# A change to a kernel

A Trainium2 kernel in raw Bass. Each change is traced through the code before it is run; then its result is given, and at the end why.

## The inputs

The reference program's inputs, by name, type and shape:

~~~text
x: float32 [128, 64, 128]
ctx_1024: float32 [128, 64, 128]
cond_1024: float32 [128, 128]
L0_xcond_Wq: float32 [128, 128]
L0_xcond_bq: float32 [128]
L0_xcond_Wkv: float32 [128, 256]
L0_xcond_bkv: float32 [256]
L0_xcond_Wp: float32 [128, 128]
L0_xcond_bp: float32 [128]
L0_xcond_Wss_q: float32 [128, 256]
L0_xcond_bss_q: float32 [256]
L0_xcond_Wss_kv: float32 [128, 256]
L0_xcond_bss_kv: float32 [256]
~~~

## The kernel

This version passes the check below. Parts that the changes do not touch are left out, as marked.

~~~python
import concourse.bass as bass
from concourse import mybir
from contextlib import ExitStack
def cross_attention_kernel(
    nc: bass.Bass,
    x: bass.AP,
    ctx_in: bass.AP,
    cond: bass.AP,
    Wq: bass.AP,
    bq: bass.AP,
    Wkv: bass.AP,
    bkv: bass.AP,
# ... lines 13 to 19 left out
):
# ... lines 21 to 25 left out
    B, L, H = x.shape
    NH = 16
    DH = H // NH
    EPS = 1e-5
    SCALE = float(DH) ** -0.5
    P = 128
    HP = NH // 2
    R = 2 * DH
    NP = 4
    GB = 2 * NP
    COLS = GB * L
    GROUPS = B // GB
    Q_TERMS = [0, 0, 0, 1, 1, 2]
    K_TERMS = [0, 1, 2, 0, 1, 0]
    TERMS = len(Q_TERMS)
    SROWS = TERMS * R
    AROWS = SROWS + 4
    NEWTON = 3
    LINKS = 4 + 3 * NEWTON
    MAGIC = 0x5F3759DF
    RING = 3
    LAG = 3
    VC = 32
    x_g = x.rearrange("(g n b) s h -> g (b s) n h", n=NP, b=2)
    c_g = ctx_in.rearrange("(g n b) s h -> g (b s) n h", n=NP, b=2)
    o_g = out.rearrange("(g n b) s h -> g (b s) n h", n=NP, b=2)
    ctx = ExitStack()
    with ctx:
# ... lines 54 to 57 left out
        wq = sb("wq", [P, H])
        wkv = sb("wkv", [P, 2 * H])
        wp = sb("wp", [P, H])
        wq_r = sb("wq_r", [P, H])
        wk_r = sb("wk_r", [P, H])
        wss = sb("wss", [P, 2, 2 * H])
        row_bss = sb("row_bss", [1, 2, 2 * H])
        row_bq = sb("row_bq", [1, H])
        row_bkv = sb("row_bkv", [1, 2 * H])
        row_bq_r = sb("row_bq_r", [1, H])
        row_bk_r = sb("row_bk_r", [1, H])
        bp_all = sb("bp_all", [P, H])
        ones_row = sb("ones_row", [1, P])
        ident = sb("ident", [P, P])
        ident_b = sb("ident_b", [P, P], bf16)
        head_ones = sb("head_ones", [2 * 64, GB, 2, L], bf16)
        cnd = sb("cnd", [P, H])
        sig = sb("sig", [P, H])
        sil = sb("sil", [P, H])
        silT = sb("silT", [P, B])
        ada = sb("ada", [P, 4, B])
        fb = sb("fb", [P, 3, B])
        X = sb("X", [P, RING, NP, H])
        C = sb("C", [P, RING, NP, H])
        XB = sb("XB", [P, RING, NP, H])
# ... lines 83 to 88 left out
        XN = sb("XN", [P, 2 * NP, H])
        xT = sb("xT", [P, COLS])
        cT = sb("cT", [P, COLS])
        qk = sb("qk", [P, 2, COLS])
        qk_res = sb("qk_res", [P, 2, COLS])
        parts = sb("parts", [P, 2, 3, COLS], bf16)
        kspread = sb("kspread", [P, 3, GB, 2, L], bf16)
        QS = [sb(f"QS{i}", [P, HP, COLS], bf16) for i in range(RING)]
        KS = [sb(f"KS{i}", [P, HP, GB, 2 * L], bf16) for i in range(RING)]
        VB = [sb(f"VB{i}", [P, GB, HP, VC]) for i in range(RING)]
        nmax = sb("nmax", [P, 2, HP, NP])
        nmax_b = sb("nmax_b", [P, 2, 2 * HP * NP], bf16)
        nmaxT = sb("nmaxT", [P, P], bf16)
        E = sb("E", [P, 2, COLS])
        U = sb("U", [P, 2, COLS])
        rden = sb("rden", [P, 2, NP * 4, 2])
        ON = sb("ON", [P, NP, 2, 4, 2, DH])
        OT = sb("OT", [P, COLS])
        Y = sb("Y", [P, NP, H])
        def bank(name):
# ... lines 109 to 116 stand in the diff
        ident_zero = sem("ident_zero")
        ident_ready = sem("ident_ready")
        ones_ready = sem("ones_ready")
        zeros_ready = sem("zeros_ready")
        kones_in = sem("kones_in")
# ... lines 122 to 124 left out
        silT_done = sem("silT_done")
        silT_ready = sem("silT_ready")
# ... lines 127 to 130 left out
        x_in, c_in, y_out, m_in = sem("x_in"), sem("c_in"), sem("y_out"), sem("m_in")
        q_in = [sem(f"q_in{i}") for i in range(3)]
        k_in = [sem(f"k_in{i}") for i in range(3)]
        bstat_ready, meanvar_ready = [sem("bstat_ready0"), sem("bstat_ready1")], sem("meanvar_ready")
        root = [sem(f"root{i}") for i in range(LINKS)]
        xn_ready, cn_ready, xb_ready = sem("xn_ready"), sem("cn_ready"), sem("xb_ready")
        s_done = [sem(f"s_done{j}") for j in range(HP)]
        max_done = [sem(f"max_done{j}") for j in range(HP)]
        nmax_hi, nmax_lo = sem("nmax_hi"), sem("nmax_lo")
        mT_done, mT_ready = sem("mT_done"), sem("mT_ready")
        xT_done, cT_done = sem("xT_done"), sem("cT_done")
        xT_ready, cT_ready = sem("xT_ready"), sem("cT_ready")
        q_done, k_done, v_done = sem("q_done"), sem("k_done"), sem("v_done")
        q_ready, k_ready, v_ready = sem("q_ready"), sem("k_ready"), sem("v_ready")
        hi_ready = [sem("q_hi"), sem("k_hi")]
        res_ready = [sem("q_res"), sem("k_res")]
        mid_ready = [sem("q_mid"), sem("k_mid")]
        lo_ready = [sem("q_lo"), sem("k_lo")]
        kspread_ready = [sem(f"kspread_ready{i}") for i in range(3)]
        st_done = [sem(f"st_done{j}") for j in range(HP)]
        exp_done = [sem(f"exp_done{j}") for j in range(HP)]
        pv_done = [sem(f"pv_done{j}") for j in range(HP)]
        u_ready = [sem("u_ready0"), sem("u_ready1")]
        ut_done = [sem("ut_done0"), sem("ut_done1")]
        rden_ready = [sem("rden_ready0"), sem("rden_ready1")]
        on_ready = [sem("on_ready0"), sem("on_ready1")]
# ... lines 157 to 171 stand in the diff
            return (t - 1, slot - LAG, 1) if slot >= LAG else (t - 2, slot - LAG + HP, 2)
        def valued(t, slot):
            return attended(t, slot - 1) if slot else (t - 2, HP - LAG - 1, 2)
        def by_batch(ap):
            return ap.rearrange("p (b s) -> p b s", b=GB)
        def per_batch(src, g):
            return src[:, bass.ds(g * GB, GB)].unsqueeze(2).to_broadcast([P, GB, L])
        def used_up(eng, i, part, t):
            if i == 0:
                eng.wait_ge(q_in[part], 16 * Q_TERMS.count(part) * (t + 1))
            else:
                eng.wait_ge(kspread_ready[part], t + 1)
        block = ctx.enter_context(nc.Block())
        @block.sync
        def _(sp):
            sp.dma_start(cnd[:, :], cond).then_inc(cond_in, 16)
            sp.dma_start(wss[:, 0, :], Wss_q).then_inc(w_in, 16)
            sp.dma_start(wss[:, 1, :], Wss_kv).then_inc(w_in, 16)
            sp.dma_start(row_bss[:, 0, :], bss_q.unsqueeze(0)).then_inc(w_in, 16)
            sp.dma_start(row_bss[:, 1, :], bss_kv.unsqueeze(0)).then_inc(w_in, 16)
            sp.dma_start(X[:, 0], x_g[0]).then_inc(x_in, 16)
            sp.dma_start(C[:, 0], c_g[0]).then_inc(c_in, 16)
            sp.dma_start(wq[:, :], Wq).then_inc(w_in, 16)
            sp.dma_start(wkv[:, :], Wkv).then_inc(w_in, 16)
            sp.dma_start(wp[:, :], Wp).then_inc(w_in, 16)
            sp.dma_start(row_bq[:, :], bq.unsqueeze(0)).then_inc(w_in, 16)
            sp.dma_start(row_bkv[:, :], bkv.unsqueeze(0)).then_inc(w_in, 16)
            sp.dma_start(bp_all[:, :], bp.partition_broadcast(P)).then_inc(w_in, 16)
            sp.wait_ge(ones_ready, 2)
            for i in range(RING):
# ... lines 202 to 225 stand in the diff
            sp.wait_ge(y_out, 16 * GROUPS)
            sp.wait_ge(kones_in, 16 * 4 * RING)
        @block.gpsimd
        def _(pool):
            nc.gpsimd.memset(ident[:, :], 0.0).then_inc(ident_zero, 1)
            nc.gpsimd.memset(ident_b[:, :], 0.0).then_inc(ident_zero, 1)
            pool.wait_ge(ident_zero, 2)
            for m in (ident, ident_b):
# ... lines 234 to 246 stand in the diff
                        nc.gpsimd.tensor_tensor(parts[:, i, 2, :], qk_res[:, i, :], parts[:, i, 1, :],
                                                ALU.subtract).then_inc(lo_ready[i], 1)
                    new = (ring + 1) % RING
                    if late:
                        pool.wait_ge(y_ready, t - 1)
                    nc.gpsimd.tensor_tensor(XB[:, new], X[:, new],
                                            bp_all[:, :].unsqueeze(1).to_broadcast([P, NP, H]),
                                            ALU.add).then_inc(xb_ready, 1)
            steps(pool, step)
        @block.scalar
        def _(act):
            act.wait_ge(cond_in, 16)
            nc.scalar.activation(sig[:, :], cnd[:, :], ACT.Exp, scale=-1.0).then_inc(cond_exp, 1)
            def normalise(g, ring, inputs, n0, ready):
                for n in range(NP):
                    ins = nc.scalar.activation(XN[:, n0 + n, :], inputs[:, ring, n, :], ACT.Identity,
                                               bias=shift[:, n0 + n:n0 + n + 1], scale=rstd[:, n0 + n:n0 + n + 1])
                ins.then_inc(ready, 1)
            def exp(g, j, prev):
                act.wait_ge(st_done[j], g + 1)
                if j >= 2:
                    act.wait_ge(pv_done[j - 2], g + 1)
                elif prev:
                    act.wait_ge(pv_done[j + 6], g)
                nc.scalar.activation(E[:, j % 2, :], T_ps[j % 2][:, :], ACT.Exp, scale=SCALE).then_inc(exp_done[j], 1)
            def unnormalised(g, half, prev):
# ... lines 273 to 289 stand in the diff
                        used_up(act, i, 0, t)
                    nc.scalar.activation(parts[:, i, 0, :], qk[:, i, :], ACT.Copy).then_inc(hi_ready[i], 1)
                def middle(i):
                    act.wait_ge(res_ready[i], t + 2)
                    if maxima:
                        used_up(act, i, 1, t)
                    nc.scalar.activation(parts[:, i, 1, :], qk_res[:, i, :], ACT.Copy).then_inc(mid_ready[i], 1)
                def exp_of_slot(slot):
# ... lines 298 to 342 stand in the diff
                            ins = nc.scalar.activation(
                                v_dst[64 * h2:64 * h2 + 64, :, b, :, h2 * DH:(h2 + 1) * DH],
# ... lines 345 to 361 stand in the diff
            nc.vector.memset(ones_row[:, :], 1.0).then_inc(ones_ready, 1)
            nc.vector.memset(head_ones[:, :, :, :].bitcast(fp32), 0.0).then_inc(cond_dve, 1)
            for v in VB:
                nc.vector.memset(v[:, :, :, :], 0.0).then_inc(cond_dve, 1)
            dve.wait_ge(cond_dve, 1 + RING)
            nc.vector.memset(head_ones[0:HP, :, 0, :], 1.0)
            nc.vector.memset(head_ones[64:64 + HP, :, 1, :], 1.0).then_inc(ones_ready, 1)
            for v in VB:
                nc.vector.memset(v[0:64, :, :, R:R + 1], 1.0)
                nc.vector.memset(v[64:128, :, :, R + 1:R + 2], 1.0).then_inc(cond_dve, 1)
            dve.wait_ge(cond_dve, 1 + 2 * RING)
            nc.vector.memset(kspread[:, :, :, :, :].bitcast(fp32), 0.0).then_inc(zeros_ready, 1)
            dve.wait_ge(w_in, 16 * N_W)
            for dst, src in ((wq_r, wq[:, :]), (wk_r, wkv[:, 0:H]), (row_bq_r, row_bq[:, :]),
                             (row_bk_r, row_bkv[:, 0:H])):
                ins = nc.vector.tensor_copy(dst[:, :].rearrange("i (r hp) -> i r hp", r=R),
                                            src.rearrange("i (hp r) -> i r hp", r=R))
            ins.then_inc(w_ready, 1)
            dve.wait_ge(cond_exp, 1)
            nc.vector.tensor_scalar(sig[:, :], sig[:, :], 1.0, None, ALU.add).then_inc(cond_dve, 1)
            dve.wait_ge(cond_dve, 2 + 2 * RING)
            nc.vector.reciprocal(sig[:, :], sig[:, :]).then_inc(cond_dve, 1)
# ... lines 384 to 396 stand in the diff
            def row_stats(g, ring, inputs, arrived, n0):
                dve.wait_ge(arrived, 16 * (g + 1))
                for n in range(NP):
                    ins = nc.vector.bn_stats(bstat[:, n0 + n, :], inputs[:, ring, n, :])
# ... lines 401 to 407 stand in the diff
                for n in range(2 * NP):
                    ins = nc.vector.bn_aggr(meanvar[:, n, :], bstat[:, n, :])
                ins.then_inc(meanvar_ready, 1)
            def root_link(g, i):
                i32 = mybir.dt.int32
                dve.wait_ge(meanvar_ready if i == 0 else root[i - 1], g + 1)
                if i == 0:
                    ins = nc.vector.tensor_scalar(var_eps[:, :], meanvar[:, :, 1], EPS, None, ALU.add)
                elif i == 1:
                    ins = nc.vector.tensor_scalar(newton[:, 0, :].bitcast(i32), var_eps[:, :].bitcast(i32), 1, None,
                                                  ALU.logical_shift_right)
                elif i == 2:
                    ins = nc.vector.tensor_scalar(rstd[:, :].bitcast(i32), newton[:, 0, :].bitcast(i32),
                                                  -1.0, float(MAGIC), ALU.mult, ALU.add)
                elif i == LINKS - 1:
                    ins = nc.vector.scalar_tensor_tensor(shift[:, :], meanvar[:, :, 0], -1.0, rstd[:, :],
                                                         ALU.mult, ALU.mult)
                elif i % 3 == 0:
                    ins = nc.vector.tensor_tensor(newton[:, 0, :], rstd[:, :], rstd[:, :], ALU.mult)
                elif i % 3 == 1:
                    ins = nc.vector.scalar_tensor_tensor(newton[:, 1, :], newton[:, 0, :], -0.5, var_eps[:, :],
                                                         ALU.mult, ALU.mult)
                else:
# ... lines 431 to 449 stand in the diff
                        dve.wait_ge(hi_ready[i], t + 1)
                        dve.wait_ge(res_ready[i], t + 1)
                    nc.vector.tensor_tensor(by_batch(qk[:, i, :]), by_batch(src[:, :]),
                                            per_batch(fb[:, i, :], t + 1), ALU.add).then_inc(ready, 1)
                def spread(part, ready):
# ... lines 455 to 460 stand in the diff
                    ins.then_inc(kspread_ready[part], 1)
                def maximum(j):
                    dve.wait_ge(s_done[j], t + 1)
                    if j == 0 and early:
                        dve.wait_ge(nmax_lo, t)
                    nc.vector.tensor_reduce(nmax[:, :, j, :].rearrange("p h n -> p n h"),
# ... lines 467 to 473 stand in the diff
                    if since(t, 3):
                        dve.wait_ge(ot_done, t - 2)
                    for h in range(2):
                        ins = nc.vector.tensor_tensor(
                            ON[:, :, half, :, h, :],
                            src[:, :, h * DH:(h + 1) * DH].rearrange("p (n j) d -> p n j d", n=NP),
# ... lines 480 to 549 stand in the diff
                        dve.wait_ge(mT_done, t)
                    flat = nmax[:, :, :, :].rearrange("p h j n -> p (h j n)")
                    nc.vector.tensor_copy(nmax_b[:, 0, :], flat).then_inc(nmax_hi, 1)
                    dve.wait_ge(nmax_hi, t + 1)
                    nc.vector.tensor_tensor(nmax_b[:, 1, :], flat, nmax_b[:, 0, :],
                                            ALU.subtract).then_inc(nmax_lo, 1)
                if late:
                    dve.wait_ge(yp_done, t - 1)
# ... lines 558 to 576 stand in the diff
            ins.then_inc(ada_done, 1)
            pe.wait_ge(ada_ready, 1)
# ... lines 579 to 585 stand in the diff
            pe.wait_ge(fb_ready, 1)
            def scores_k(g, ring, j, prev):
                if j >= 2:
                    pe.wait_ge(exp_done[j - 2], g + 1)
                elif prev:
                    pe.wait_ge(exp_done[j + 6], g)
                for b in range(GB):
                    ins = nc.tensor.matmul(T_ps[j % 2][:, b * L:(b + 1) * L], KS[ring][0:AROWS, j, b, :],
                                           QS[ring][0:AROWS, j, b * L:(b + 1) * L], start=True, stop=True)
# ... lines 595 to 608 stand in the diff
                    elif early:
                        pe.wait_ge(max_done[j + 6], t)
                    for b in range(2):
                        for n in range(NP):
                            c = (2 * n + b) * L
                            ins = nc.tensor.matmul(
                                S_ps[j % 2][64 * b:64 * b + 64, n * 2 * L:(n + 1) * 2 * L],
# ... lines 616 to 726 stand in the diff
_OUTS = [((128, 64, 128), 'float32')]
def kernel(**inputs):
# ... lines 729 to 745 left out
~~~

## The check

Each version is built for the chip and then run in the instruction-level simulator with its race detector on. The run must end, and the outputs must be finite and agree with the reference within bounds. A version can fail by a data race, a semaphore race, a deadlock, NaN or inf, wrong values, a read of memory that it has not written, or a refusal by the build. The simulator fills memory that was never written with NaN and refuses most reads of bytes that still belong to an earlier tile.

## Change 1, to the kernel above

~~~diff
--- before.py
+++ after.py
@@ -109,8 +109,10 @@
             return ctx.enter_context(nc.psum_tensor(name, [P, 512], fp32))
         S_ps = [bank("S0"), bank("S1")]
         T_ps = [bank("T0"), bank("T1")]
-        O_ps = [bank("O0"), bank("O1")]
-        M_ps = [bank("M0"), bank("M1")]
+        O_ps = bank("O")
+        A_ps = bank("bankA")
+        B_ps = bank("bankB")
+        C_ps = bank("bankC")
         w_in = sem("w_in")
         w_ready = sem("w_ready")
         cond_in = sem("cond_in")
@@ -157,15 +159,16 @@
         ot_done, ot_ready, yp_done, y_ready = sem("ot_done"), sem("ot_ready"), sem("yp_done"), sem("y_ready")
         N_W = 10
         def steps(eng, step):
-            first, last = 3, 3 + (GROUPS - 2 - 3) // RING * RING
-            for t in range(-1, first):
-                step(t, t % RING, stats=True, prep=True, maxima=t >= 0, early=t >= 1, late=t >= 2)
-            with eng.Fori(first, last, RING) as t:
+            first, last = 3, 3 + (GROUPS - 3 - 3) // RING * RING
+            for t in range(-2, first):
+                step(t, t % RING, load=True, norm=True, prep=t >= -1, maxima=t >= 0, early=t >= 1, late=t >= 2)
+            with eng.Fori(first, last - RING + 1, RING) as t:
                 for i in range(RING):
-                    step(t + i, (first + i) % RING, stats=True, prep=True, maxima=True, early=True, late=True)
+                    step(t + i, (first + i) % RING, load=True, norm=True, prep=True, maxima=True, early=True,
+                         late=True)
             for t in range(last, GROUPS + 2):
-                step(t, t % RING, stats=t + 2 < GROUPS, prep=t + 1 < GROUPS, maxima=t < GROUPS,
-                     early=t - 1 < GROUPS, late=True)
+                step(t, t % RING, load=t + 3 < GROUPS, norm=t + 2 < GROUPS, prep=t + 1 < GROUPS,
+                     maxima=t < GROUPS, early=t - 1 < GROUPS, late=True)
         def since(t, n):
             return not isinstance(t, int) or t >= n
         def attended(t, slot):
@@ -202,24 +205,30 @@
                 for r in range(4):
                     sp.dma_start(KS[i][SROWS + r:SROWS + r + 1, :, :, :],
                                  head_ones[64 * (r % 2):64 * (r % 2) + HP, :, :, :]).then_inc(kones_in, 16)
-            def step(t, ring, stats, prep, maxima, early, late):
+            def step(t, ring, load, norm, prep, maxima, early, late):
                 if since(t, 3):
                     sp.wait_ge(y_ready, t - 2)
                     sp.dma_start(o_g[t - 3], Y[:, :, :]).then_inc(y_out, 16)
-                if stats:
-                    if since(t, 1):
-                        sp.wait_ge(xb_ready, t)
-                    sp.dma_start(X[:, (ring + 2) % RING], x_g[t + 2]).then_inc(x_in, 16)
-                    sp.dma_start(C[:, (ring + 2) % RING], c_g[t + 2]).then_inc(c_in, 16)
-                if prep:
-                    if late:
-                        sp.wait_ge(st_done[HP - 1], t - 1)
+                if early:
+                    sp.wait_ge(mT_ready, t)
+                    sp.dma_start(QS[(ring - 1) % RING][SROWS:AROWS, :, :], nmaxT[:, :]).then_inc(m_in, 16)
+                if load:
+                    if since(t, 0):
+                        sp.wait_ge(xb_ready, t + 1)
+                    sp.dma_start(X[:, ring], x_g[t + 3]).then_inc(x_in, 16)
+                    sp.dma_start(C[:, ring], c_g[t + 3]).then_inc(c_in, 16)
+                if prep:
                     for part in range(3):
                         sp.wait_ge(kspread_ready[part], t + 2)
                         for term in range(TERMS):
                             if K_TERMS[term] == part:
                                 sp.dma_start(KS[(ring + 1) % RING][term * R:(term + 1) * R, :, :, :],
                                              kspread[:, part, :, :, :]).then_inc(k_in[part], 16)
+                        sp.wait_ge((hi_ready, mid_ready, lo_ready)[part][0], t + 2)
+                        for term in range(TERMS):
+                            if Q_TERMS[term] == part:
+                                sp.dma_start(QS[(ring + 1) % RING][term * R:(term + 1) * R, :, :],
+                                             parts[:, 0, part, :]).then_inc(q_in[part], 16)
             steps(sp, step)
             sp.wait_ge(y_ready, GROUPS)
             sp.dma_start(o_g[GROUPS - 1], Y[:, :, :]).then_inc(y_out, 16)
@@ -234,13 +243,13 @@
                 nc.gpsimd.affine_select(out=m[:, :], in_=m[:, :], compare_op=ALU.not_equal, fill=1.0, base=0,
                                         pattern=[[-1, P]], channel_multiplier=1).then_inc(ident_ready, 1)
             pool.wait_ge(w_in, 16 * N_W)
-            def step(t, ring, stats, prep, maxima, early, late):
-                if prep:
-                    for i in range(2):
+            def step(t, ring, load, norm, prep, maxima, early, late):
+                if prep:
+                    for i in (1, 0):
                         pool.wait_ge(hi_ready[i], t + 2)
                         nc.gpsimd.tensor_tensor(qk_res[:, i, :], qk[:, i, :], parts[:, i, 0, :],
                                                 ALU.subtract).then_inc(res_ready[i], 1)
-                    for i in range(2):
+                    for i in (1, 0):
                         pool.wait_ge(mid_ready[i], t + 2)
                         if maxima:
                             used_up(pool, i, 2, t)
@@ -273,17 +282,9 @@
                 act.wait_ge(pv_done[4 * half + 3], g + 1)
                 if prev:
                     act.wait_ge(ut_done[half], g)
-                nc.scalar.activation(U[:, half, :], O_ps[half][:, :], ACT.Copy).then_inc(u_ready[half], 1)
-            act.wait_ge(root[-1], 1)
-            normalise(0, 0, X, 0, xn_ready)
-            normalise(0, 0, C, NP, cn_ready)
-            def step(t, ring, stats, prep, maxima, early, late):
+                nc.scalar.activation(U[:, half, :], O_ps[:, :], ACT.Copy).then_inc(u_ready[half], 1)
+            def step(t, ring, load, norm, prep, maxima, early, late):
                 new = (ring + 1) % RING
-                def q_stack(part):
-                    for term in range(TERMS):
-                        if Q_TERMS[term] == part:
-                            act.dma_start(QS[new][term * R:(term + 1) * R, :, :],
-                                          parts[:, 0, part, :]).then_inc(q_in[part], 16)
                 def first(i):
                     act.wait_ge((q_ready, k_ready)[i], t + 2)
                     if maxima:
@@ -298,45 +299,40 @@
                     g, j, behind = attended(t, slot)
                     if early if behind == 1 else late:
                         exp(g, j, since(t, behind + 1))
+                exp_of_slot(0)
                 if early:
                     act.wait_ge(mT_done, t)
                     if late:
                         act.wait_ge(m_in, 16 * (t - 1))
-                    nc.scalar.activation(nmaxT[:, :], M_ps[1][:, 0:P // 2].bitcast(bf16),
+                    nc.scalar.activation(nmaxT[:, :], B_ps[:, 0:P // 2].bitcast(bf16),
                                          ACT.Copy).then_inc(mT_ready, 1)
-                    act.wait_ge(mT_ready, t)
-                    act.dma_start(QS[(ring - 1) % RING][SROWS:AROWS, :, :], nmaxT[:, :]).then_inc(m_in, 16)
-                exp_of_slot(0)
-                if late:
-                    unnormalised(t - 2, 0, since(t, 3))
                 exp_of_slot(1)
+                if prep:
+                    first(1)
                 exp_of_slot(2)
                 if prep:
                     first(0)
-                    if late:
-                        act.wait_ge(st_done[HP - 1], t - 1)
-                    act.wait_ge(hi_ready[0], t + 2)
-                    q_stack(0)
                 exp_of_slot(3)
-                if prep:
-                    first(1)
                 if late:
                     unnormalised(t - 2, 1, since(t, 3))
                 if prep:
+                    middle(1)
+                exp_of_slot(4)
+                if norm:
+                    act.wait_ge(root[-1], t + 3)
+                    if prep:
+                        act.wait_ge(cT_done, t + 2)
+                    normalise(t + 2, (ring + 2) % RING, C, NP, cn_ready)
+                if prep:
                     middle(0)
-                exp_of_slot(4)
-                if prep:
-                    act.wait_ge(mid_ready[0], t + 2)
-                    q_stack(1)
                 exp_of_slot(5)
                 if prep:
-                    middle(1)
                     act.wait_ge(v_done, t + 2)
                     if not maxima:
                         act.wait_ge(zeros_ready, 1)
                     if late:
                         act.wait_ge(pv_done[HP - 1], t - 1)
-                    v_src = M_ps[0][:, :].rearrange("p (n hp h2 d) -> p n hp h2 d", n=NP, hp=HP, h2=2)
+                    v_src = A_ps[:, :].rearrange("p (n hp h2 d) -> p n hp h2 d", n=NP, hp=HP, h2=2)
                     v_dst = VB[new][:, :, :, :].rearrange("p (n b) hp c -> p n b hp c", b=2)
                     for b in range(2):
                         for h2 in range(2):
@@ -345,17 +341,13 @@
                                 v_src[64 * b:64 * b + 64, :, :, h2, :], ACT.Copy)
                     ins.then_inc(v_ready, 1)
                 exp_of_slot(6)
-                if stats:
-                    act.wait_ge(root[-1], t + 3)
-                    act.wait_ge(xT_done, t + 2)
+                if norm:
+                    if prep:
+                        act.wait_ge(xT_done, t + 2)
                     normalise(t + 2, (ring + 2) % RING, X, 0, xn_ready)
                 exp_of_slot(7)
-                if prep:
-                    act.wait_ge(lo_ready[0], t + 2)
-                    q_stack(2)
-                if stats:
-                    act.wait_ge(cT_done, t + 2)
-                    normalise(t + 2, (ring + 2) % RING, C, NP, cn_ready)
+                if early:
+                    unnormalised(t - 1, 0, late)
             steps(act, step)
         @block.vector
         def _(dve):
@@ -384,13 +376,13 @@
             dve.wait_ge(cond_dve, 3 + 2 * RING)
             nc.vector.tensor_tensor(sil[:, :], cnd[:, :], sig[:, :], ALU.mult).then_inc(silu_ready, 1)
             dve.wait_ge(silT_done, 1)
-            nc.vector.tensor_copy(silT[:, :], M_ps[0][:, 0:B]).then_inc(silT_ready, 1)
+            nc.vector.tensor_copy(silT[:, :], A_ps[:, 0:B]).then_inc(silT_ready, 1)
             dve.wait_ge(ada_done, 1)
-            a4 = M_ps[1][:, :].rearrange("p (a b) -> p a b", a=4)
+            a4 = B_ps[:, :].rearrange("p (a b) -> p a b", a=4)
             nc.vector.tensor_scalar(ada[:, 0:4:2, :], a4[:, 0:4:2, :], 1.0, None, ALU.add)
             nc.vector.tensor_copy(ada[:, 1:4:2, :], a4[:, 1:4:2, :]).then_inc(ada_ready, 1)
             dve.wait_ge(fb_done, 1)
-            nc.vector.tensor_copy(fb[:, :, :], M_ps[0][:, 0:3 * B].rearrange("p (a b) -> p a b", a=3))\
+            nc.vector.tensor_copy(fb[:, :, :], A_ps[:, 0:3 * B].rearrange("p (a b) -> p a b", a=3))\
                 .then_inc(fb_ready, 1)
             dve.wait_ge(fb_ready, 1)
             dve.wait_ge(ada_ready, 1)
@@ -401,7 +393,7 @@
                 ins.then_inc(bstat_ready[n0 // NP], 1)
             def await_row_stats(g):
                 if since(g, 1):
-                    dve.wait_ge(cn_ready, g)
+                    dve.wait_ge(xn_ready, g)
                 dve.wait_ge(bstat_ready[0], g + 1)
                 dve.wait_ge(bstat_ready[1], g + 1)
             def mean_and_variance():
@@ -431,19 +423,13 @@
                     ins = nc.vector.scalar_tensor_tensor(rstd[:, :], newton[:, 1, :], 1.5, rstd[:, :],
                                                          ALU.add, ALU.mult)
                 ins.then_inc(root[i], 1)
-            row_stats(0, 0, X, x_in, 0)
-            row_stats(0, 0, C, c_in, NP)
-            await_row_stats(0)
-            mean_and_variance()
-            for i in range(LINKS):
-                root_link(0, i)
-            def step(t, ring, stats, prep, maxima, early, late):
+            def step(t, ring, load, norm, prep, maxima, early, late):
                 def scaled(src, dst, i, done, used, ready):
-                    dve.wait_ge(done, t + 2)
-                    if maxima:
-                        dve.wait_ge(used, t + 1)
+                    dve.wait_ge(done, t + 3)
+                    if prep:
+                        dve.wait_ge(used, t + 2)
                     nc.vector.tensor_tensor(by_batch(dst[:, :]), by_batch(src[:, :]),
-                                            per_batch(ada[:, i, :], t + 1), ALU.mult).then_inc(ready, 1)
+                                            per_batch(ada[:, i, :], t + 2), ALU.mult).then_inc(ready, 1)
                 def biased(src, i, done, ready):
                     dve.wait_ge(done, t + 2)
                     if maxima:
@@ -455,6 +441,8 @@
                     dve.wait_ge(ready[1], t + 2)
                     if maxima:
                         dve.wait_ge(k_in[part], 16 * K_TERMS.count(part) * (t + 1))
+                    if part == 0 and late:
+                        dve.wait_ge(st_done[HP - 1], t - 1)
                     for h2 in range(2):
                         p = slice(64 * h2, 64 * h2 + 64)
                         ins = nc.vector.tensor_copy(kspread[p, part, :, h2, :], by_batch(parts[p, 1, part, :]))
@@ -467,7 +455,7 @@
                                             S_ps[j % 2][:, :].rearrange("p (n h k) -> p n h k", n=NP, h=2),
                                             AX.X, ALU.max, negate=True).then_inc(max_done[j], 1)
                 def divide(half):
-                    src = M_ps[half][:, :].rearrange("p (n c) -> p n c", c=VC)
+                    src = (A_ps, B_ps)[half][:, :].rearrange("p (n c) -> p n c", c=VC)
                     dve.wait_ge(ut_done[half], t - 1)
                     nc.vector.reciprocal(rden[:, half], src[:, :, R:R + 2]).then_inc(rden_ready[half], 1)
                     dve.wait_ge(rden_ready[half], t - 1)
@@ -480,70 +468,58 @@
                             rden[:, half, :, h].rearrange("p (n j) -> p n j", n=NP).unsqueeze(3)
                                 .to_broadcast([P, NP, 4, DH]), ALU.mult)
                     ins.then_inc(on_ready[half], 1)
-                if prep:
-                    scaled(M_ps[0], xT, 0, xT_done, q_done, xT_ready)
-                if maxima:
-                    maximum(0)
-                if prep:
-                    scaled(M_ps[1], cT, 2, cT_done, v_done, cT_ready)
-                if maxima:
-                    maximum(1)
-                if stats:
+                def maximum_of_slot(slot):
+                    if maxima:
+                        maximum(slot)
+                def root_links(start, stop):
+                    if norm:
+                        for i in range(start, stop):
+                            root_link(t + 2, i)
+                if prep:
+                    biased(C_ps, 1, k_done, k_ready)
+                if norm:
+                    row_stats(t + 2, (ring + 2) % RING, C, c_in, NP)
+                maximum_of_slot(0)
+                if prep:
+                    biased(A_ps, 0, q_done, q_ready)
+                if norm:
                     row_stats(t + 2, (ring + 2) % RING, X, x_in, 0)
-                if prep:
-                    biased(M_ps[0], 0, q_done, q_ready)
-                if maxima:
-                    maximum(2)
-                if stats:
-                    row_stats(t + 2, (ring + 2) % RING, C, c_in, NP)
-                if prep:
-                    biased(M_ps[1], 1, k_done, k_ready)
-                if stats:
+                if norm:
                     await_row_stats(t + 2)
-                if maxima:
-                    maximum(3)
-                if stats:
+                maximum_of_slot(1)
+                if norm:
                     mean_and_variance()
-                    root_link(t + 2, 0)
+                root_links(0, 1)
+                maximum_of_slot(2)
+                if prep:
+                    spread(0, hi_ready)
+                root_links(1, 4)
                 if late:
                     divide(0)
-                if stats:
-                    root_link(t + 2, 1)
-                if prep:
-                    spread(0, hi_ready)
-                if stats:
-                    root_link(t + 2, 2)
-                if maxima:
-                    maximum(4)
-                if stats:
-                    root_link(t + 2, 3)
+                root_links(4, 7)
+                maximum_of_slot(3)
+                root_links(7, 10)
                 if late:
                     divide(1)
-                if stats:
-                    for i in range(4, 7):
-                        root_link(t + 2, i)
-                if maxima:
-                    maximum(5)
-                if stats:
-                    for i in range(7, 10):
-                        root_link(t + 2, i)
+                root_links(10, LINKS)
                 if prep:
                     spread(1, mid_ready)
-                if stats:
-                    for i in range(10, LINKS):
-                        root_link(t + 2, i)
-                if maxima:
-                    maximum(6)
+                maximum_of_slot(4)
+                if norm:
+                    scaled(C_ps, cT, 2, cT_done, v_done, cT_ready)
+                maximum_of_slot(5)
                 if late:
                     dve.wait_ge(ot_done, t - 1)
                     if since(t, 3):
                         dve.wait_ge(yp_done, t - 2)
-                    nc.vector.tensor_tensor(by_batch(OT[:, :]), by_batch(M_ps[1][:, :]),
+                    nc.vector.tensor_tensor(by_batch(OT[:, :]), by_batch(B_ps[:, :]),
                                             per_batch(fb[:, 2, :], t - 2), ALU.add).then_inc(ot_ready, 1)
-                if maxima:
-                    maximum(7)
                 if prep:
                     spread(2, lo_ready)
+                maximum_of_slot(6)
+                if norm:
+                    scaled(C_ps, xT, 0, xT_done, q_done, xT_ready)
+                maximum_of_slot(7)
                 if maxima:
                     dve.wait_ge(max_done[HP - 1], t + 1)
                     if early:
@@ -558,19 +534,19 @@
                     dve.wait_ge(xb_ready, t - 1)
                     if since(t, 3):
                         dve.wait_ge(y_out, 16 * (t - 2))
-                    nc.vector.tensor_tensor(Y[:, :, :], M_ps[0][:, :].rearrange("p (n h) -> p n h", n=NP),
+                    nc.vector.tensor_tensor(Y[:, :, :], A_ps[:, :].rearrange("p (n h) -> p n h", n=NP),
                                             XB[:, (ring - 2) % RING], ALU.add).then_inc(y_ready, 1)
             steps(dve, step)
         @block.tensor
         def _(pe):
             pe.wait_ge(ident_ready, 2)
             pe.wait_ge(silu_ready, 1)
-            nc.tensor.transpose(M_ps[0][:, 0:B], sil[:, :], ident[:, :]).then_inc(silT_done, 1)
+            nc.tensor.transpose(A_ps[:, 0:B], sil[:, :], ident[:, :]).then_inc(silT_done, 1)
             pe.wait_ge(ones_ready, 1)
             pe.wait_ge(w_in, 16 * N_W)
             pe.wait_ge(silT_ready, 1)
             for a in range(4):
-                dst = M_ps[1][:, a * B:(a + 1) * B]
+                dst = B_ps[:, a * B:(a + 1) * B]
                 cols = slice(a % 2 * H, (a % 2 + 1) * H)
                 nc.tensor.matmul(dst, wss[:, a // 2, cols], silT[:, :], start=True, stop=False)
                 ins = nc.tensor.matmul(dst, row_bss[:, a // 2, cols], ones_row[:, :], start=False, stop=True)
@@ -579,7 +555,7 @@
             pe.wait_ge(w_ready, 1)
             for a, (w, row, src) in enumerate(((wq_r[:, :], row_bq_r[:, :], 1), (wk_r[:, :], row_bk_r[:, :], 3),
                                                (wkv[:, H:2 * H], row_bkv[:, H:2 * H], 3))):
-                dst = M_ps[0][:, a * B:(a + 1) * B]
+                dst = A_ps[:, a * B:(a + 1) * B]
                 nc.tensor.matmul(dst, w, ada[:, src, :], start=True, stop=False)
                 ins = nc.tensor.matmul(dst, row, ones_row[:, :], start=False, stop=True)
             ins.then_inc(fb_done, 1)
@@ -595,14 +571,16 @@
                 ins.then_inc(st_done[j], 1)
             def values(g, ring, j, prev):
                 pe.wait_ge(exp_done[j], g + 1)
-                if prev and j % 4 == 0:
-                    pe.wait_ge(u_ready[j // 4], g)
+                if j == 4:
+                    pe.wait_ge(u_ready[0], g + 1)
+                elif prev and j == 0:
+                    pe.wait_ge(u_ready[1], g)
                 r = 32 * (j % 4)
                 for b in range(GB):
-                    ins = nc.tensor.matmul(O_ps[j // 4][r:r + VC, b * L:(b + 1) * L], VB[ring][:, b, j, :],
+                    ins = nc.tensor.matmul(O_ps[r:r + VC, b * L:(b + 1) * L], VB[ring][:, b, j, :],
                                            E[:, j % 2, b * L:(b + 1) * L], start=True, stop=True)
                 ins.then_inc(pv_done[j], 1)
-            def step(t, ring, stats, prep, maxima, early, late):
+            def step(t, ring, load, norm, prep, maxima, early, late):
                 def scores_q(j):
                     if j >= 2:
                         pe.wait_ge(max_done[j - 2], t + 1)
@@ -616,111 +594,117 @@
                                 QS[ring][0:SROWS, j, c:c + L], KS[ring][0:SROWS, j, 2 * n + b, :],
                                 start=True, stop=True)
                     ins.then_inc(s_done[j], 1)
-                def heads_of_slot(slot):
+                def attention_of_slot(slot):
+                    g, j, behind = attended(t, slot)
+                    if early if behind == 1 else late:
+                        scores_k(g, (ring - behind) % RING, j, since(t, behind + 1))
                     g, j, behind = valued(t, slot)
                     if early if behind == 1 else late:
                         values(g, (ring - behind) % RING, j, since(t, behind + 1))
+                def maxima_of_slot(slot):
                     if maxima:
                         scores_q(slot)
-                    g, j, behind = attended(t, slot)
-                    if early if behind == 1 else late:
-                        scores_k(g, (ring - behind) % RING, j, since(t, behind + 1))
-                def transposed(ps, n0, done):
+                def transposed(n0, done):
                     for n in range(NP):
-                        ins = nc.tensor.transpose(ps[:, n * P:(n + 1) * P], XN[:, n0 + n, :], ident[:, :])
+                        ins = nc.tensor.transpose(C_ps[:, n * P:(n + 1) * P], XN[:, n0 + n, :], ident[:, :])
                     ins.then_inc(done, 1)
                 def outputs_back(half):
                     pe.wait_ge(u_ready[half], t - 1)
                     for n in range(NP):
-                        ins = nc.tensor.transpose(M_ps[half][:, n * P:(n + 1) * P],
+                        ins = nc.tensor.transpose((A_ps, B_ps)[half][:, n * P:(n + 1) * P],
                                                   U[:, half, n * P:(n + 1) * P], ident[:, :])
                     ins.then_inc(ut_done[half], 1)
-                if prep:
-                    pe.wait_ge(xn_ready, t + 2)
+                attention_of_slot(0)
+                if early:
+                    pe.wait_ge(nmax_lo, t)
+                    if since(t, 3):
+                        pe.wait_ge(ot_ready, t - 2)
+                    elif late:
+                        pe.wait_ge(mT_ready, t - 1)
+                    nc.tensor.transpose(B_ps[:, 0:P // 2].bitcast(bf16),
+                                        nmax_b[:, :, :].rearrange("p a c -> p (a c)"),
+                                        ident_b[:, :]).then_inc(mT_done, 1)
+                if prep:
+                    pe.wait_ge(cT_ready, t + 2)
+                    pe.wait_ge(xT_ready, t + 2)
+                    nc.tensor.matmul(C_ps[:, :], wk_r[:, :], cT[:, :], start=True, stop=True).then_inc(k_done, 1)
+                if maxima:
+                    for part in range(3):
+                        pe.wait_ge(k_in[part], 16 * K_TERMS.count(part) * (t + 1))
+                        pe.wait_ge(q_in[part], 16 * Q_TERMS.count(part) * (t + 1))
+                maxima_of_slot(0)
+                attention_of_slot(1)
+                if prep:
+                    pe.wait_ge(xT_ready, t + 2)
                     if since(t, 3):
                         pe.wait_ge(y_ready, t - 2)
                     elif maxima:
                         pe.wait_ge(v_ready, t + 1)
-                    transposed(M_ps[0], 0, xT_done)
-                if maxima:
-                    for part in range(3):
-                        pe.wait_ge(q_in[part], 16 * Q_TERMS.count(part) * (t + 1))
-                        pe.wait_ge(k_in[part], 16 * K_TERMS.count(part) * (t + 1))
-                heads_of_slot(0)
+                    nc.tensor.matmul(A_ps[:, :], wq_r[:, :], xT[:, :], start=True, stop=True).then_inc(q_done, 1)
+                maxima_of_slot(1)
+                attention_of_slot(2)
+                maxima_of_slot(2)
                 if early:
-                    pe.wait_ge(nmax_lo, t)
-                    if since(t, 3):
-                        pe.wait_ge(ot_ready, t - 2)
-                    else:
-                        pe.wait_ge(k_ready, t + 1)
-                    nc.tensor.transpose(M_ps[1][:, 0:P // 2].bitcast(bf16),
-                                        nmax_b[:, :, :].rearrange("p a c -> p (a c)"),
-                                        ident_b[:, :]).then_inc(mT_done, 1)
-                if prep:
-                    pe.wait_ge(cn_ready, t + 2)
-                    if early:
-                        pe.wait_ge(mT_ready, t)
-                    elif maxima:
-                        pe.wait_ge(k_ready, t + 1)
-                    transposed(M_ps[1], NP, cT_done)
-                heads_of_slot(1)
-                if prep:
-                    pe.wait_ge(xT_ready, t + 2)
-                    nc.tensor.matmul(M_ps[0][:, :], wq_r[:, :], xT[:, :], start=True, stop=True).then_inc(q_done, 1)
-                heads_of_slot(2)
-                if prep:
-                    pe.wait_ge(cT_ready, t + 2)
-                    nc.tensor.matmul(M_ps[1][:, :], wk_r[:, :], cT[:, :], start=True, stop=True).then_inc(k_done, 1)
+                    pe.wait_ge(m_in, 16 * t)
+                    if not late:
+                        pe.wait_ge(kones_in, 16 * 4 * RING)
+                attention_of_slot(3)
                 if late:
                     if prep:
                         pe.wait_ge(q_ready, t + 2)
                     else:
                         pe.wait_ge(y_ready, t - 2)
                     outputs_back(0)
+                maxima_of_slot(3)
                 if early:
-                    pe.wait_ge(m_in, 16 * t)
-                    if not late:
-                        pe.wait_ge(kones_in, 16 * 4 * RING)
-                heads_of_slot(3)
-                if late:
-                    if prep:
-                        pe.wait_ge(k_ready, t + 2)
-                    elif early:
+                    pe.wait_ge(v_ready, t)
+                attention_of_slot(4)
+                if late:
+                    if early:
                         pe.wait_ge(mT_ready, t)
                     else:
                         pe.wait_ge(ot_ready, t - 2)
                     outputs_back(1)
-                if early:
-                    pe.wait_ge(v_ready, t)
-                heads_of_slot(4)
+                maxima_of_slot(4)
+                attention_of_slot(5)
                 if prep:
                     if late:
                         pe.wait_ge(on_ready[0], t - 1)
                     else:
                         pe.wait_ge(q_ready, t + 2)
-                    pe.wait_ge(cT_ready, t + 2)
                     for n in range(NP):
-                        ins = nc.tensor.matmul(M_ps[0][:, n * H:(n + 1) * H], cT[:, n * P:(n + 1) * P],
+                        ins = nc.tensor.matmul(A_ps[:, n * H:(n + 1) * H], cT[:, n * P:(n + 1) * P],
                                                wkv[:, H:2 * H], start=True, stop=True)
                     ins.then_inc(v_done, 1)
-                heads_of_slot(5)
+                if norm:
+                    pe.wait_ge(cn_ready, t + 3)
+                    if prep:
+                        pe.wait_ge(k_ready, t + 2)
+                    transposed(NP, cT_done)
+                maxima_of_slot(5)
+                attention_of_slot(6)
                 if late:
                     pe.wait_ge(on_ready[0], t - 1)
                     pe.wait_ge(on_ready[1], t - 1)
                     for n in range(NP):
-                        ins = nc.tensor.transpose(M_ps[1][:, n * P:(n + 1) * P],
+                        ins = nc.tensor.transpose(B_ps[:, n * P:(n + 1) * P],
                                                   ON[:, n].rearrange("p a j h d -> p (a j h d)"), ident[:, :])
                     ins.then_inc(ot_done, 1)
-                heads_of_slot(6)
+                maxima_of_slot(6)
+                attention_of_slot(7)
+                if norm:
+                    pe.wait_ge(xn_ready, t + 3)
+                    pe.wait_ge(cT_ready, t + 3)
+                    transposed(0, xT_done)
                 if late:
                     pe.wait_ge(ot_ready, t - 1)
                     if prep:
                         pe.wait_ge(v_ready, t + 2)
                     for n in range(NP):
-                        ins = nc.tensor.matmul(M_ps[0][:, n * H:(n + 1) * H], OT[:, n * P:(n + 1) * P],
+                        ins = nc.tensor.matmul(A_ps[:, n * H:(n + 1) * H], OT[:, n * P:(n + 1) * P],
                                                wp[:, :], start=True, stop=True)
                     ins.then_inc(yp_done, 1)
-                heads_of_slot(7)
+                maxima_of_slot(7)
             steps(pe, step)
 _INS = ['x', 'ctx_1024', 'cond_1024', 'L0_xcond_Wq', 'L0_xcond_bq', 'L0_xcond_Wkv', 'L0_xcond_bkv', 'L0_xcond_Wp',
         'L0_xcond_bp', 'L0_xcond_Wss_q', 'L0_xcond_bss_q', 'L0_xcond_Wss_kv', 'L0_xcond_bss_kv']
~~~

### Trace

1. Hunks in order.
 - Banks: `O_ps` becomes one bank; `M_ps[0]`/`M_ps[1]` become `A_ps`, `B_ps`, `C_ps`.
 - `steps`: starts at t=-2; flags `load`/`norm` replace `stats`; the `Fori` end changes.
 - SP: takes over the `nmaxT` and `QS` DMAs (`m_in`, `q_in`); loads group t+3; its `st_done` wait goes.
 - Pool: index 1 is handled before 0.
 - ACT: prologue and DMAs go; `normalise` C before X; `unnormalised(t - 1, 0, late)` at step end.
 - DVE: prologue goes; `scaled` moves to group t+2 through `C_ps`; `spread` gains the `st_done` wait; maxima re-slotted.
 - PE: scores_k before values, transposes to the step's end, `values` waits changed.

2. Constants: B=128, L=64, so GB=8, GROUPS=16, COLS=512, HP=8, SROWS=96. Banks: S2+T2+O+A+B+C = 8, each [P,512] fp32 = 2 KiB. The Trainium skill's PSUM page gives 8 banks per partition, so this fits exactly.

3. Loop bounds: `last = 3 + (16-6)//3*3 = 12`, `Fori(3, 10, 3)` gives t=3,6,9, bodies 3..11; the tail runs 12..17. Largest load in the loop is 11+3=14; t=12 loads 15; t=13 has load false. Does a symbolic bound leave range? With t at most 9, `x_g[t + 3]` reaches 14. Every group is covered once: preamble 0, t=-2 loads 1, t=-1 loads 2, t=0 loads 3. The slot is `ring` = t%3 = (t+3)%3; at t=-2, ring 1 for group 1.

4. X/C reuse: the load at t overwrites group t after `sp.wait_ge(xb_ready, t + 1)`. XB(t) is Pool's step t-1. It follows `hi_ready[i]` >= t+1, which follows q/k projection, transposes and both normalises of group t. Those in turn follow `bn_stats`. C is covered through `hi_ready[1]`. At t=0 the count is 1, group 0. Closed.
 - `row_stats(0)` waits for 16 on `x_in`, and SP can have loads 0, 1 and 2 in flight together. The skill's DMA page warns that a shared semaphore can reach a threshold through a later DMA's increments. Are these new? The earlier form already had loads 0 and 1 open together; three instead of two is the same exposure on one SP queue, but a residual risk, not a proof of safety.

5. `C_ps` chain at step t: `transposed(NP, cT_done)` waits `k_ready` t+2, so `biased(C_ps,1)` has read. `scaled(C_ps, cT...)` gives cT_ready t+3; `transposed(0, xT_done)` waits cT_ready t+3. The next step's k matmul waits both cT_ready and xT_ready at (t+1)+2 = t+3. At t=-2 the counts are 1, and at t=-1 the k matmul waits 1. cT overwrite waits v_done t+2, xT overwrite waits q_done t+2. No gap.

6. `A_ps`, with writers q, outputs_back(0), v, yp in step t.
 - q waits `y_ready, t - 2` (Y of step t-1), or `v_ready, t + 1` at t=0..2; step 1 has no yp.
 - outputs_back(0) waits q_ready t+2, or y_ready t-2 at t=15..17.
 - v waits on_ready[0] t-1 or q_ready.
 - yp waits v_ready t+2; without prep, on_ready[0] was already waited for.
 - Set-up: fb_ready precedes all steps on PE.

7. `B_ps`: mT waits ot_ready t-2 (t>=3) or mT_ready 1 at t=2; t=1 follows ada_ready. outputs_back(1) waits mT_ready t, or ot_ready 15 at t=17. The ON transposes wait on_ready[1]. Each reader is done before the next write.

8. `O_ps` is shared by both halves. values j=4 waits `u_ready[0], g + 1`; j=0 waits `u_ready[1], g`. At t=5: slot 0 handles (3,4), with u_ready[0]>=4 from ACT's end of step 4; slot 3 handles (3,7); ACT then does `unnormalised(3,1)` giving u_ready[1]=4; slot 4 handles (4,0) waiting u_ready[1]>=4. All four 32-row strips are written before U is read. U[0] overwrite: `late` adds ut_done[0]>=t-1, reached by outputs_back(0) in that same step. At t=1 late is false and nothing is there to protect. At t=16 half 0 of group 15 runs; at t=17 half 1.

9. Removed waits. SP's and ACT's `st_done[HP-1]` wait is gone: what protects `KS[new]` and `QS[new]` (group t-2)? DVE's `if part == 0 and late: dve.wait_ge(st_done[HP - 1], t - 1)` precedes `kspread_ready[0]`, and SP waits that before either DMA. scores_q of t-2 is earlier on PE, whose matmuls complete in order per the skill's TensorE page. ACT's q waits are replaced by SP's `(hi_ready, mid_ready, lo_ready)[part][0]`. `nmaxT`: SP waits mT_ready t; ACT waits m_in 16(t-1) before overwriting; PE waits m_in 16t before slot 3, the first use.

10. `await_row_stats` now waits xn_ready, the later of the two normalises, before rstd/shift/meanvar are rewritten. XN halves wait cT_done and xT_done at t+2. Pool's 1-then-0 order keeps the pairs `hi_ready[i]`/`res_ready[i]` and `mid_ready[i]`/`lo_ready[i]`. No name loses its writer.

11. Deadlock, mid step t.
 - PE slot 0 needs exps of step t-1. mT needs nmax_lo from DVE t-1; the k matmul needs DVE t-1; q_in/k_in need SP t-1.
 - DVE: biased C, max0, biased A (q matmul is before scores_q(1)), max1.
 - ACT: exp0, mT, exp1, first(1), exp2, first(0), exp3.
 - outputs_back(0) needs q_ready, which follows max0 only. DVE spread(0) needs st_done[7], which is PE slot 2, already issued. divide(0) needs ut_done[0], slot 3.

12. Later in that step: cn_ready needs root 12, which follows max3 and divide(1). scores_q(3) and outputs_back(1) both precede PE's `pe.wait_ge(cn_ready, t + 3)`. ACT reaches it after exp4, whose inputs are st_done[1] and pv_done[7]. scaled C follows max4 (scores_q(4) earlier). xn_ready follows v_ready and exp6, both fed before PE's slot 7 end. yp needs ot_ready after max5; scores_q(5) is earlier. exp7 and `unnormalised` need pv2 and pv3 of PE slots 6 and 7. No cycle.

13. SP in that step: y_ready t-2 from DVE t-1, mT_ready t from early ACT, xb_ready t+1 from Pool t-1 (whose y_ready t-2 has been met), then the parts. PE's m_in wait depends only on the first two. Start and end: t=-2 needs only preamble loads, and t=17 ends with y_ready 16, yp of group 15. The counts close.

14. Weighing: no certain fault appears. The riskiest new access is the single `O_ps` bank, closed by `pe.wait_ge(u_ready[0], g + 1)`; next are the cross-step `C_ps` reuse, closed by the paired cT_ready/xT_ready wait, and the three-load `x_in` count, which stays a small doubt. Left-out lines are not guessed at. The forecast is a pass.

Verdict before the run: it passes the check (chance of passing: 85 in 100).

### Result

The version failed with a semaphore race.

~~~text
SemaphoreRace: DVE (I-1263) waits for semaphore $118 c_in >= 32, which can be met by SP (I-79) (incremented it to 32) and also by SP (I-81) (incremented it to 48): on hardware the wait may pass after either.
~~~

## Trying a fix

DVE's wait for c_in >= 32 is `row_stats` of group 1 at t=-1. SP (I-79), to 32, loads that group at t=-2; SP (I-81), to 48, loads group 2 at t=-1. The new `if since(t, 0)` guard leaves both loads unguarded, and without `prep` at t=-2 nothing parts them, so the third load's increments can fill the count. Later steps slip too: `xb_ready` >= t+1 orders load t+3 behind DVE work of step t-1, while DVE waits for group t+2 only in step t. Step 4 left this as a doubt. Each load is safe if it follows either the wait or the increments it counts. Waiting on SP for 16 * (t + 3), the t+3 loads already issued, supplies the latter and keeps the prefetch. `x_in` gets the same.

~~~diff
--- before.py
+++ after.py
@@ -216,4 +216,6 @@
                     if since(t, 0):
                         sp.wait_ge(xb_ready, t + 1)
+                    sp.wait_ge(x_in, 16 * (t + 3))
+                    sp.wait_ge(c_in, 16 * (t + 3))
                     sp.dma_start(X[:, ring], x_g[t + 3]).then_inc(x_in, 16)
                     sp.dma_start(C[:, ring], c_g[t + 3]).then_inc(c_in, 16)
~~~

The counts are 16 at t=-2, 32 at t=-1 and 48 at t=0, each exactly what SP has already issued, so every uncounted increment follows the counted ones. The new waits depend only on issued DMAs and close no cycle. The `q_in`, `k_in`, `m_in` and `y_out` chains already have a wait before each next round. What remains is a fault in the large reordering that this early message hid; a pass is likelier. Chance of passing: 84 in 100.

The patched version passed the check.

The run confirms that the check accepts the patch, which was not run on a chip. It cures the fault: every load waits for exactly the increments already issued on `x_in` and `c_in`. The change's earlier prefetch stays, but loads of successive groups no longer overlap, and SP's later DMAs of the step are issued only after the new waits. The two new waits were not tested apart, so whether the `x_in` wait is needed is not shown.

## Why change 1 failed

An increment that a wait does not count is safe when ordered after that wait, or after the increments that it counts; here group 2's load had neither order against the wait for 32. Before the change, SP's `kspread_ready` waits of step t-1 gave the first order, since DVE's `spread` followed both `row_stats`. A chip would be at risk: the Trainium skill's DMA page says a later DMA's early engine completions can fill the count, and reports stale data on trn2. No run printed here shows that harm in this kernel.

The trace in hindsight. Step 4 reached the place: "three instead of two is the same exposure on one SP queue". It carried the old overlap forward without tracing the old order, in which group 2's load came after DVE's wait for group 1. The change moved each load one step ahead and lost that order.

Step 4 was right that printed lines show no order between the old load 1 and the wait for 16; why the checker accepted that is not shown. One queue gives no completion order by the DMA page that step 4 cited, and a DMA's packets may be spread over several engines.

Step 4 also confined the doubt to loads 0, 1 and 2, though it holds through the loads of every later step. Step 9 listed removed waits but not this lost ordering, and step 14 ranked it "a small doubt".

To carry over. When a change issues DMAs earlier on a semaphore that they share, check for each of them that the new DMA is issued after its consumer's wait for the preceding count, or after the increments which that wait counts; a wait that frees the buffer does not by itself prove either.
